# Pre-norm graph layer: layernorm, ReLU, edge messages, segment sum, residual

A Trainium2 kernel in raw Bass, and a series of changes to it. Each change is traced through the code, then its result is given.

The vector engine normalises `x` into `xc`, which is stored to `h_table` and reloaded and split into an fp16 two-part `table`. Source numbers, relative destinations and weights are transposed on the tensor engine through `turn`, so that each edge sits on a partition. The main loop runs over `C` = 125 chunks of 3200 edges, five slots of five 128-edge tiles, once per 64-wide destination window. Slot 4 gets its `h` rows by indirect DMA alone; for the other slots they come partly by indirect DMA and partly by one-hot matmuls into `found`, from which `choose` picks the high digit; `sum_up` multiplies `vals` by the weighted one-hot `sel` into `seg`, and `add_up` adds that to `acc`. Per-slot semaphores counted by `turn_no` order the engines, and a last matmul with `w_cols` plus `x_sb` gives the output.

## The reference

~~~python
import numpy as np
import jax
import jax.numpy as jnp
def _softmax(x, axis=-1):
    return jax.nn.softmax(x, axis=axis)
def _gelu(x):
    return jax.nn.gelu(x, approximate=True)
def _silu(x):
    return jax.nn.silu(x)
def _sigmoid(x):
    return jax.nn.sigmoid(x)
def _layernorm(x, axis=-1, eps=1e-05):
    m = jnp.mean(x, axis=axis, keepdims=True)
    v = jnp.var(x, axis=axis, keepdims=True)
    return (x - m) / jnp.sqrt(v + eps)
def _scatter_add(tgt, idx, src, axis=0):
    return tgt.at[idx].add(src)
def _segment_sum(src, seg, n):
    return jax.ops.segment_sum(src, seg, n)
kernel_name = 'mk_gnn_preln_d1_gnn_r8_0f360e'
def setup_inputs(seed: int=0):
    np.random.seed(seed)
    _w = jnp.asarray
    def _rec_inputs():
        import jax
        import jax.numpy as jnp
        _gk = jax.random.key(seed)
        x = -0.0009044 + 1 * jax.random.normal(jax.random.fold_in(_gk, 1), (12500, 16), jnp.float32)
        src = jax.random.randint(jax.random.fold_in(_gk, 2), (400000,), 0, 12500, jnp.int32)
        dst = jnp.minimum((12500 * jax.random.uniform(jax.random.fold_in(_gk, 3), (400000,)) ** 2.0).astype(jnp.int32), 99999)
        _o = jnp.argsort(dst, stable=True)
        src = src[_o]
        dst = dst[_o]
        edge_attr_64 = -2.32664e-05 + 0.999985 * jax.random.normal(jax.random.fold_in(_gk, 12), (400000, 64), jnp.float32)
        edge_weight1 = jax.random.uniform(jax.random.fold_in(_gk, 13), (400000, 1), jnp.float32, 0.0, 1)
        return (x, src, dst, edge_attr_64, edge_weight1)
    x, src, dst, edge_attr_64, edge_weight1 = _rec_inputs()
    def _L0_gnn_setup():
        import jax, jax.numpy as jnp
        import numpy as np
        N_NODES = 12500
        N_EDGES = 800000
        H = 16
        RF_DIM = 64
        key = jax.random.key(seed)
        ks = jax.random.split(key, 7)
        feat = jax.random.normal(ks[0], (N_NODES, H), dtype=jnp.float32)
        review_feat = jax.random.normal(ks[1], (N_EDGES, RF_DIM), dtype=jnp.float32)
        edge_w = jax.random.uniform(ks[2], (N_EDGES, 1), dtype=jnp.float32)
        src_idx = jax.random.randint(ks[3], (N_EDGES,), 0, N_NODES, dtype=jnp.int32)
        dst_idx = jax.random.randint(ks[4], (N_EDGES,), 0, N_NODES, dtype=jnp.int32)
        b1 = float(np.sqrt(6.0 / (H + H)))
        W_node = jax.random.uniform(ks[5], (H, H), minval=-b1, maxval=b1, dtype=jnp.float32)
        b2 = float(np.sqrt(6.0 / (H + RF_DIM)))
        W_review = jax.random.uniform(ks[6], (H, RF_DIM), minval=-b2, maxval=b2, dtype=jnp.float32)
        return {'feat': feat, 'review_feat': review_feat, 'edge_w': edge_w, 'src_idx': src_idx, 'dst_idx': dst_idx, 'W_node': W_node, 'W_review': W_review}
    _L0_gnn_all = _L0_gnn_setup()
    _L0_gnn_in = {k: v for k, v in _L0_gnn_all.items() if k in ('W_node', 'W_review')}
    del _L0_gnn_all
    return {'x': x, 'src': src, 'dst': dst, 'edge_attr_64': edge_attr_64, 'edge_weight1': edge_weight1, 'L0_gnn_W_node': _L0_gnn_in['W_node'], 'L0_gnn_W_review': _L0_gnn_in['W_review']}
def reference(x, src, dst, edge_attr_64, edge_weight1, L0_gnn_W_node, L0_gnn_W_review):
    import jax
    import jax.numpy as jnp
    def _L0_gnn_ref(feat, review_feat, edge_w, src_idx, dst_idx, W_node, W_review):
        import jax, jax.numpy as jnp
        import numpy as np
        N_NODES = 12500
        N_EDGES = 800000
        H = 16
        RF_DIM = 64
        h = feat @ W_node.T
        rf = review_feat @ W_review.T
        m = (h[src_idx] + rf) * edge_w
        rst = jax.ops.segment_sum(m, dst_idx, num_segments=N_NODES)
        return rst
    h = jnp.maximum(_layernorm(x, axis=-1), 0.0)
    x = x + _L0_gnn_ref(h, edge_attr_64, edge_weight1, src, dst, L0_gnn_W_node, L0_gnn_W_review)
    return x
_drawn_inputs = setup_inputs
def setup_inputs(seed=0):
    import zlib
    import numpy as np
    out = dict(_drawn_inputs(seed))
    spreads = {}
    factors = {}
    for name, (base, spread) in spreads.items():
        noise = np.random.default_rng([zlib.crc32(name.encode()), seed]).standard_normal(out[name].shape)
        drawn = base * np.exp(spread * noise) if base else spread * noise
        out[name] = jnp.asarray(drawn.astype(out[name].dtype))
    for name, factor in factors.items():
        out[name] = (out[name] * factor).astype(out[name].dtype)
    return out
~~~

## The kernel

This version passes the check below.

~~~python
from contextlib import ExitStack
import concourse.bass as bass
from concourse import mybir
ALU = mybir.AluOpType
ACT = mybir.ActivationFunctionType
AX = mybir.AxisListType
F32 = mybir.dt.float32
I32 = mybir.dt.int32
F16 = mybir.dt.float16
P = 128
J = 5
S = 5
T = S * J
GROUP = J * P
CHUNK = S * GROUP
WINDOW = 64
EPS = 1e-5
PE_TILES = (2, 3, 3, 2, 0)
HALVES = ((0, 1), (2, 3))
ORDER = (0, 1, 2, 4, 3)
G = sum(PE_TILES)
FIRST = [sum(PE_TILES[:s]) for s in range(S)]
NBD = 7
NA = 14
DIGIT_B = NA * P
SCALE = 8192.0
def bass_gnn_preln(
    nc: bass.Bass,
    x: bass.AP,
    src: bass.AP,
    dst: bass.AP,
    edge_attr: bass.AP,
    edge_weight: bass.AP,
    w_node: bass.AP,
    w_review: bass.AP,
    out: bass.AP,
):
    N, H = x.shape
    E, R = edge_attr.shape
    F = R + H
    C = E // CHUNK
    NP = N // C
    assert E == C * CHUNK and C <= P and N == C * NP and F <= P
    assert N <= NBD * DIGIT_B and DIGIT_B <= 2048 and NBD * H * max(PE_TILES) <= 512
    NPAD = NBD * DIGIT_B
    h_table = nc.dram_tensor("h_table", (NPAD, H), F32, kind="Internal").ap()
    low_dram = nc.dram_tensor("low_dram", (C, G * P), F16, kind="Internal").ap()
    base_dram = nc.dram_tensor("base_dram", (2, C * S), F32, kind="Internal").ap()
    BANK = 512
    QUAD = 4
    parts = [(k, min(QUAD, T - k)) for k in range(0, T, QUAD)]
    high_parts = [(k, min(QUAD, G - k)) for k in range(0, G, QUAD)]
    NB = BANK // H
    out_parts = [(i, min(NB, NP - i)) for i in range(0, NP, NB)]
    with ExitStack() as ctx:
        def sb(name, shape, dt=F32):
            return ctx.enter_context(nc.sbuf_tensor(name, shape, dt))
        def sem(name):
            return ctx.enter_context(nc.semaphore(name))
        x_sb = sb("x_sb", [C, NP, H])
        xc = sb("xc", [C, NP, H])
        work = sb("work", [P, NP * H])
        sq = work[0:C, :].rearrange("p (i f) -> p i f", f=H)
        h_rows = work[:, 0:NPAD // P * H]
        out_sb = work[0:C, :]
        stat = sb("stat", [C, 4, NP])
        ident = sb("ident", [P, P])
        iota_i = sb("iota_i", [P, WINDOW], I32)
        iota = sb("iota", [P, WINDOW])
        w_rows = sb("w_rows", [H, F])
        w_cols = sb("w_cols", [F, H])
        arena = sb("arena", [P, 3 * CHUNK])
        src_f = arena[0:C, 0:CHUNK]
        dst_f = arena[0:C, CHUNK:2 * CHUNK]
        wgt_f = arena[0:C, 2 * CHUNK:3 * CHUNK]
        src_i = src_f.bitcast(I32)
        dst_i = dst_f.bitcast(I32)
        hot = []
        at = 0
        for groups in HALVES:
            n = P * sum(PE_TILES[s] for s in groups)
            hot.append(arena[:, at:at + NA * n // 2].bitcast(F16).rearrange("p (a n) -> p a n", a=NA))
            at += NA * n // 2
        span = sb("span", [C, 3, S])
        span_row = sb("span_row", [1, 2, C * S])
        reach = sb("reach", [1, 1])
        reach_i = sb("reach_i", [1, 1], I32)
        base_row = sb("base_row", [1, C * S], I32)
        src_t = sb("src_t", [P, C, T], I32)
        rel_t = sb("rel_t", [P, C, T])
        wgt_t = sb("wgt_t", [P, C, T])
        idx = sb("idx", [P, S, J], I32)
        vals = sb("vals", [P, S, J, F])
        hit = sb("hit", [P, S, J, WINDOW], F16)
        sel = sb("sel", [P, S, J, WINDOW])
        pe_src = vals[0:C].rearrange("p s j f -> p (s j f)")[:, 0:G * P]
        pe_cut = sel[0:C].rearrange("p s j w -> p (s j w)")[:, 0:G * P]
        high = sb("high", [C, G * P])
        low = sb("low", [C, G * P], F16)
        low_all = sb("low_all", [P, G * P], F16)
        high_t = sb("high_t", [P, C, G])
        own_i = sb("own_i", [P, NA], I32)
        own = sb("own", [P, NA])
        digit_i = sb("digit_i", [P, NBD], I32)
        digit = sb("digit", [P, NBD])
        table = sb("table", [P, NA, 2, NBD * H], F16)
        zeros = sb("zeros", [P, H])
        pick = sb("pick", [P, G, NBD])
        picked_h = sb("picked_h", [P, 2, max(PE_TILES) * NBD * H])
        acc = sb("acc", [F, N + WINDOW])
        banks = [ctx.enter_context(nc.psum_tensor(f"bank{i}", [P, BANK], F32)) for i in range(8)]
        seg = banks[:S]
        turn = banks[S:]
        found = banks[S:S + 2]
        x_in = sem("x_in")
        src_in = sem("src_in")
        zeros_made = sem("zeros_made")
        zeros_stored = sem("zeros_stored")
        h_back = sem("h_back")
        low_done = sem("low_done")
        high_done = sem("high_done")
        low_stored = sem("low_stored")
        high_placed = sem("high_placed")
        table_done = sem("table_done")
        src_read = sem("src_read")
        low_in = [sem("low_in_a"), sem("low_in_b")]
        hot_in = [sem("hot_in_a"), sem("hot_in_b")]
        found_in = [sem(f"found_in{s}") for s in range(S)]
        masked = [sem(f"masked{s}") for s in range(S)]
        pick_in = sem("pick_in")
        picked = [sem(f"picked{s}") for s in range(S)]
        hit_in = [sem(f"hit_in{s}") for s in range(S)]
        dst_in = sem("dst_in")
        wgt_in = sem("wgt_in")
        w_in = sem("w_in")
        ident_zero = sem("ident_zero")
        ident_done = sem("ident_done")
        iota_made = sem("iota_made")
        chain = sem("chain")
        var_done = sem("var_done")
        std_done = sem("std_done")
        h_done = sem("h_done")
        h_stored = sem("h_stored")
        src_float = sem("src_float")
        rel_done = sem("rel_done")
        span_done = sem("span_done")
        span_out = sem("span_out")
        span_in = sem("span_in")
        reach_done = sem("reach_done")
        turned = sem("turned")
        src_placed = sem("src_placed")
        rel_placed = sem("rel_placed")
        wgt_placed = sem("wgt_placed")
        w_turned = sem("w_turned")
        w_placed = sem("w_placed")
        ea_in = [sem(f"ea_in{s}") for s in range(S)]
        idx_in = [sem(f"idx_in{s}") for s in range(S)]
        h_in = [sem(f"h_in{s}") for s in range(S)]
        sel_in = [sem(f"sel_in{s}") for s in range(S)]
        slot_free = [sem(f"slot_free{s}") for s in range(S)]
        slots_begun = sem("slots_begun")
        acc_step = sem("acc_step")
        shifted = sem("shifted")
        all_added = sem("all_added")
        product = sem("product")
        out_done = sem("out_done")
        out_stored = sem("out_stored")
        block = ctx.enter_context(nc.Block())
        def columns(half):
            start = FIRST[HALVES[half][0]]
            return slice(P * start, P * (start + sum(PE_TILES[s] for s in HALVES[half])))
        def passes_on(eng):
            eng.wait_ge(reach_done, 1)
            far = eng.value_load(reach_i[0:1, 0:1], min_val=0, max_val=N)
            return far // WINDOW + 1
        @block.sync
        def _(sp):
            sp.dma_start(src_i, src.rearrange("(c e) -> c e", c=C)).then_inc(src_in, 16)
            sp.dma_start(x_sb[:], x.rearrange("(p i) f -> p i f", p=C)).then_inc(x_in, 16)
            sp.dma_start(dst_i, dst.rearrange("(c e) -> c e", c=C)).then_inc(dst_in, 16)
            sp.dma_start(wgt_f, edge_weight.rearrange("(c e) o -> c (e o)", c=C)).then_inc(wgt_in, 16)
            sp.dma_start(w_rows[:, 0:R], w_review).then_inc(w_in, 16)
            sp.dma_start(w_rows[:, R:F], w_node).then_inc(w_in, 16)
            sp.wait_ge(h_done, 1)
            sp.dma_start(h_table[0:N, :].rearrange("(p i) f -> p i f", p=C), xc[:]).then_inc(h_stored, 16)
            sp.wait_ge(zeros_made, 1)
            sp.dma_start(h_table[N:NPAD, :], zeros[0:NPAD - N, :]).then_inc(zeros_stored, 16)
            sp.wait_ge(h_stored, 16)
            sp.wait_ge(zeros_stored, 16)
            sp.dma_start(h_rows.rearrange("p (k f) -> p k f", f=H),
                         h_table.rearrange("(k p) f -> p k f", p=P)).then_inc(h_back, 16)
            sp.wait_ge(span_done, 1)
            sp.dma_start(base_dram.rearrange("k (c s) -> c k s", c=C), span[:, 0:2, :]).then_inc(span_out, 16)
            sp.wait_ge(span_out, 16)
            sp.dma_start(span_row[:], base_dram.rearrange("(o k) g -> o k g", o=1)).then_inc(span_in, 16)
            sp.wait_ge(low_done, 1)
            sp.dma_start(low_dram, low[:]).then_inc(low_stored, 16)
            sp.wait_ge(low_stored, 16)
            def load_low(half, chunk):
                cols = columns(half)
                sp.dma_start(low_all[:, cols], low_dram[bass.ds(chunk, 1), cols].to_broadcast([P, cols.stop - cols.start])
                             ).then_inc(low_in[half], 16)
            load_low(0, 0)
            load_low(1, 0)
            loops = passes_on(sp)
            with sp.Fori(0, loops) as ps:
                with sp.Fori(0, C) as c:
                    turn_no = sp.snap(ps * C + c + 1)
                    for s in ORDER:
                        sp.wait_ge(slot_free[s], turn_no)
                        rows = edge_attr[bass.ds(c * CHUNK + s * GROUP, GROUP), :]
                        sp.dma_start(vals[:, s, :, 0:R], rows.rearrange("(p j) f -> p j f", j=J)).then_inc(ea_in[s], 16)
                    next_chunk = sp.snap((c + 1) % C)
                    for half in range(2):
                        sp.wait_ge(hot_in[half], turn_no)
                        load_low(half, next_chunk)
            for half in range(2):
                sp.wait_ge(low_in[half], loops * (C * 16) + 16)
            for n, (i, k) in enumerate(out_parts):
                sp.wait_ge(out_done, n + 1)
                sp.dma_start(out.rearrange("(p i) f -> p (i f)", p=C)[:, i * H:(i + k) * H],
                             out_sb[:, i * H:(i + k) * H]).then_inc(out_stored, 16)
            sp.wait_ge(out_stored, 16 * len(out_parts))
        @block.gpsimd
        def _(pool):
            nc.gpsimd.memset(ident[:], 0.0).then_inc(ident_zero, 1)
            pool.wait_ge(ident_zero, 1)
            nc.gpsimd.affine_select(out=ident[:], in_=ident[:], compare_op=ALU.not_equal, fill=1.0, base=0,
                                    pattern=[[-1, P]], channel_multiplier=1).then_inc(ident_done, 1)
            nc.gpsimd.iota(iota_i[:], pattern=[[1, WINDOW]], base=0, channel_multiplier=0).then_inc(iota_made, 1)
            nc.gpsimd.iota(own_i[:], pattern=[[P, NA]], base=0, channel_multiplier=1).then_inc(iota_made, 1)
            nc.gpsimd.iota(digit_i[:], pattern=[[DIGIT_B, NBD]], base=0, channel_multiplier=0).then_inc(iota_made, 1)
            nc.gpsimd.memset(zeros[:], 0.0).then_inc(zeros_made, 1)
            nc.gpsimd.memset(acc[:], 0.0).then_inc(acc_step, 1)
            loops = passes_on(pool)
            pool.wait_ge(h_stored, 16)
            with pool.Fori(0, loops) as ps:
                with pool.Fori(0, C) as c:
                    turn_no = pool.snap(ps * C + c + 1)
                    for s in ORDER:
                        pool.wait_ge(idx_in[s], turn_no)
                        pool.sem_inc(slots_begun, 1)
                        for j in range(J - PE_TILES[s]):
                            pool.indirect_dma_start(
                                vals[:, s, j, R:F], None, h_table,
                                bass.IndirectOffsetOnAxis(ap=idx[:, s, j:j + 1], axis=0),
                            ).then_inc(h_in[s], 16)
        @block.scalar
        def _(act):
            act.wait_ge(src_in, 16)
            nc.scalar.copy(src_f, src_i).then_inc(src_float, 1)
            act.wait_ge(var_done, 1)
            nc.scalar.activation(stat[:, 2, :], stat[:, 1, :], ACT.Sqrt).then_inc(std_done, 1)
            for n, (k, m) in enumerate(parts):
                act.wait_ge(turned, n + 1)
                nc.scalar.copy(src_t[:, :, k:k + m].rearrange("p c k -> p k c"),
                               turn[n % 3][:, 0:m * C].rearrange("p (k c) -> p k c", c=C)).then_inc(src_placed, 1)
            loops = passes_on(act)
            act.wait_ge(src_placed, len(parts))
            act.wait_ge(wgt_placed, len(parts))
            with act.Fori(0, loops) as ps:
                with act.Fori(0, C) as c:
                    turn_no = act.snap(ps * C + c + 1)
                    for s in ORDER:
                        act.wait_ge(slot_free[s], turn_no)
                        nc.scalar.copy(idx[:, s, :], src_t[:, bass.ds(c, 1), s * J:(s + 1) * J].rearrange("p o j -> p (o j)")
                                       ).then_inc(idx_in[s], 1)
                    for s in ORDER:
                        act.wait_ge(hit_in[s], turn_no)
                        for j in range(J):
                            k = s * J + j
                            made = nc.scalar.activation(sel[:, s, j, :], hit[:, s, j, :], ACT.Copy,
                                                        scale=wgt_t[:, bass.ds(c, 1), k:k + 1].rearrange("p o k -> p (o k)"))
                        made.then_inc(sel_in[s], 1)
        @block.vector
        def _(dve):
            steps = [0]
            def link(ins):
                steps[0] += 1
                ins.then_inc(chain, 1)
                dve.wait_ge(chain, steps[0])
            dve.wait_ge(x_in, 16)
            link(nc.vector.tensor_reduce(stat[:, 0, :], x_sb[:], AX.X, ALU.add))
            link(nc.vector.tensor_scalar(stat[:, 1, :], stat[:, 0, :], 1.0 / H, None, ALU.mult))
            link(nc.vector.tensor_tensor(xc[:], x_sb[:], stat[:, 1, :].unsqueeze(2).to_broadcast([C, NP, H]), ALU.subtract))
            link(nc.vector.tensor_tensor(sq[:], xc[:], xc[:], ALU.mult))
            link(nc.vector.tensor_reduce(stat[:, 0, :], sq[:], AX.X, ALU.add))
            nc.vector.tensor_scalar(stat[:, 1, :], stat[:, 0, :], 1.0 / H, EPS, ALU.mult, ALU.add).then_inc(var_done, 1)
            dve.wait_ge(std_done, 1)
            link(nc.vector.reciprocal(stat[:, 3, :], stat[:, 2, :]))
            nc.vector.scalar_tensor_tensor(out=xc[:], in0=xc[:], scalar=0.0,
                                           in1=stat[:, 3, :].unsqueeze(2).to_broadcast([C, NP, H]),
                                           op0=ALU.max, op1=ALU.mult).then_inc(h_done, 1)
            dve.wait_ge(dst_in, 16)
            link(nc.vector.tensor_scalar(dst_f, dst_i, float(N), None, ALU.min))
            by_group = dst_f.rearrange("c (s e) -> c s e", s=S)
            link(nc.vector.tensor_reduce(span[:, 0, :], by_group, AX.X, ALU.min))
            link(nc.vector.tensor_reduce(span[:, 2, :], by_group, AX.X, ALU.max))
            nc.vector.tensor_tensor(span[:, 1, :], span[:, 2, :], span[:, 0, :], ALU.subtract).then_inc(span_done, 1)
            nc.vector.tensor_tensor(by_group, by_group, span[:, 0, :].unsqueeze(2).to_broadcast([C, S, GROUP]),
                                    ALU.subtract).then_inc(rel_done, 1)
            dve.wait_ge(iota_made, 1)
            link(nc.vector.tensor_copy(iota[:], iota_i[:]))
            dve.wait_ge(src_float, 1)
            tiles = src_f.rearrange("c (s p j) -> c s j p", s=S, j=J)
            for s in range(S):
                if PE_TILES[s]:
                    last = nc.vector.tensor_copy(
                        pe_src[:, FIRST[s] * P:(FIRST[s] + PE_TILES[s]) * P].rearrange("c (g p) -> c g p", p=P),
                        tiles[:, s, J - PE_TILES[s]:J, :])
            last.then_inc(src_read, 1)
            dve.wait_ge(src_read, 1)
            rest = pe_src
            for bit in (4, 2, 1):
                link(nc.vector.tensor_scalar(pe_cut, rest, float(bit * DIGIT_B), float(-bit * DIGIT_B), ALU.is_ge, ALU.mult))
                link(nc.vector.tensor_tensor(high[:], rest, pe_cut, ALU.add))
                rest = high[:]
            nc.vector.tensor_copy(low[:], high[:]).then_inc(low_done, 1)
            nc.vector.tensor_tensor(high[:], pe_src, high[:], ALU.subtract).then_inc(high_done, 1)
            dve.wait_ge(iota_made, 3)
            link(nc.vector.tensor_copy(own[:], own_i[:]))
            link(nc.vector.tensor_copy(digit[:], digit_i[:]))
            dve.wait_ge(h_back, 16)
            by_digit = h_rows.rearrange("p (b a f) -> p a b f", b=NBD, a=NA)
            parts_of = [table[:, :, i, :].rearrange("p a (b f) -> p a b f", f=H) for i in range(2)]
            for a in range(NA):
                last = nc.vector.tensor_scalar(parts_of[0][:, a], by_digit[:, a], SCALE, None, ALU.mult)
            link(last)
            for a in range(NA):
                last = nc.vector.scalar_tensor_tensor(out=parts_of[1][:, a], in0=by_digit[:, a], scalar=SCALE,
                                                      in1=parts_of[0][:, a], op0=ALU.mult, op1=ALU.subtract)
            last.then_inc(table_done, 1)
            for a, (placed, dest) in enumerate(((rel_placed, rel_t), (wgt_placed, wgt_t))):
                for i, (k, m) in enumerate(parts):
                    n = (a + 1) * len(parts) + i
                    dve.wait_ge(turned, n + 1)
                    nc.vector.tensor_copy(dest[:, :, k:k + m].rearrange("p c k -> p k c"),
                                          turn[n % 3][:, 0:m * C].rearrange("p (k c) -> p k c", c=C)).then_inc(placed, 1)
            for i, (k, m) in enumerate(high_parts):
                n = 3 * len(parts) + i
                dve.wait_ge(turned, n + 1)
                nc.vector.tensor_copy(high_t[:, :, k:k + m].rearrange("p c k -> p k c"),
                                      turn[n % 3][:, 0:m * C].rearrange("p (k c) -> p k c", c=C)).then_inc(high_placed, 1)
            dve.wait_ge(w_turned, 1)
            nc.vector.tensor_copy(w_cols[:], turn[0][0:F, 0:H]).then_inc(w_placed, 1)
            dve.wait_ge(span_in, 16)
            link(nc.vector.tensor_copy(base_row[:], span_row[:, 0, :]))
            link(nc.vector.tensor_reduce(reach[:], span_row[:, 1, :], AX.X, ALU.max))
            nc.vector.tensor_copy(reach_i[:], reach[:]).then_inc(reach_done, 1)
            loops = passes_on(dve)
            dve.wait_ge(rel_placed, len(parts))
            dve.wait_ge(wgt_placed, len(parts))
            dve.wait_ge(high_placed, len(high_parts))
            def make_hot(half):
                for a in range(NA):
                    made = nc.vector.tensor_scalar(hot[half][:, a, :], low_all[:, columns(half)], own[:, a:a + 1],
                                                   None, ALU.is_equal)
                made.then_inc(hot_in[half], 1)
            dve.wait_ge(turned, 3 * len(parts) + len(high_parts))
            dve.wait_ge(low_in[0], 16)
            make_hot(0)
            with dve.Fori(0, loops) as ps:
                with dve.Fori(0, C) as c:
                    turn_no = dve.snap(ps * C + c + 1)
                    step = dve.snap((ps * C + c) * S + 1)
                    dve.wait_ge(acc_step, step)
                    nc.vector.tensor_tensor(pick[:], high_t[:, bass.ds(c, 1), :].rearrange("p o g -> p (o g)").unsqueeze(2).to_broadcast([P, G, NBD]),
                                            digit[:].unsqueeze(1).to_broadcast([P, G, NBD]), ALU.is_equal).then_inc(pick_in, 1)
                    for s in ORDER:
                        dve.wait_ge(slot_free[s], turn_no)
                        nc.vector.tensor_tensor(hit[:, s], iota[:].unsqueeze(1).to_broadcast([P, J, WINDOW]),
                                                rel_t[:, bass.ds(c, 1), s * J:(s + 1) * J].rearrange("p o j -> p (o j)").unsqueeze(2).to_broadcast([P, J, WINDOW]),
                                                ALU.is_equal).then_inc(hit_in[s], 1)
                    def choose(s):
                        m = PE_TILES[s]
                        dve.wait_ge(found_in[s], turn_no)
                        dve.wait_ge(pick_in, turn_no)
                        if s >= 2:
                            dve.wait_ge(picked[s - 2], turn_no)
                        nc.vector.scalar_tensor_tensor(
                            out=picked_h[:, s % 2, 0:m * NBD * H].rearrange("p (g b f) -> p g b f", g=m, b=NBD),
                            in0=found[s % 2][:, 0:m * NBD * H].rearrange("p (g b f) -> p g b f", g=m, b=NBD),
                            scalar=1.0 / SCALE,
                            in1=pick[:, FIRST[s]:FIRST[s] + m, :].unsqueeze(3).to_broadcast([P, m, NBD, H]),
                            op0=ALU.mult, op1=ALU.mult).then_inc(masked[s], 1)
                        dve.wait_ge(masked[s], turn_no)
                        nc.vector.tensor_reduce(vals[:, s, J - m:J, R:F],
                                                picked_h[:, s % 2, 0:m * NBD * H].rearrange("p (g b f) -> p g f b", g=m, b=NBD),
                                                AX.X, ALU.add).then_inc(picked[s], 1)
                    def add_up(n):
                        s = ORDER[n]
                        base = dve.value_load(base_row[0:1, bass.ds(c * S + s, 1)], min_val=0, max_val=N)
                        dve.wait_ge(slot_free[s], turn_no + 1)
                        dve.wait_ge(acc_step, step + n)
                        window = acc[:, bass.ds(base, WINDOW)]
                        nc.vector.tensor_tensor(window, window, seg[s][0:F, 0:WINDOW], ALU.add).then_inc(acc_step, 1)
                    dve.wait_ge(low_in[1], turn_no * 16)
                    make_hot(1)
                    choose(0)
                    choose(1)
                    add_up(0)
                    dve.wait_ge(low_in[0], turn_no * 16 + 16)
                    make_hot(0)
                    choose(2)
                    add_up(1)
                    choose(3)
                    add_up(2)
                    add_up(3)
                    add_up(4)
                nc.vector.tensor_scalar(rel_t[:], rel_t[:], float(WINDOW), None, ALU.subtract).then_inc(shifted, 1)
                nc.vector.tensor_scalar(base_row[:], base_row[:], float(WINDOW), float(N), ALU.add, ALU.min).then_inc(shifted, 1)
                dve.wait_ge(shifted, ps * 2 + 2)
            dve.wait_ge(acc_step, loops * (C * S) + 1)
            nc.vector.tensor_copy(reach[:], reach_i[:]).then_inc(all_added, 1)
            for n, (i, k) in enumerate(out_parts):
                dve.wait_ge(product, n + 1)
                nc.vector.tensor_tensor(out_sb[:, i * H:(i + k) * H], x_sb[:, i:i + k, :].rearrange("p i f -> p (i f)"),
                                        seg[n][0:C, 0:k * H], ALU.add).then_inc(out_done, 1)
        @block.tensor
        def _(pe):
            pe.wait_ge(ident_done, 1)
            for s in range(S):
                pe.sem_inc(slot_free[s], 1)
            n = 0
            by_tile = [a.rearrange("c (s p j) -> c s j p", s=S, j=J) for a in (src_f, dst_f, wgt_f)]
            by_tile = [[a[:, k // J, k % J, :] for k in range(T)] for a in by_tile]
            by_tile.append([high[:, g * P:(g + 1) * P] for g in range(G)])
            for tiles, ready, count in zip(by_tile, (src_float, rel_done, wgt_in, high_done), (1, 1, 16, 1)):
                pe.wait_ge(ready, count)
                for k, m in (parts if len(tiles) == T else high_parts):
                    if n >= 3:
                        a, i = divmod(n - 3, len(parts))
                        pe.wait_ge((src_placed, rel_placed, wgt_placed)[a], i + 1)
                    for q in range(m):
                        last = nc.tensor.transpose(turn[n % 3][:, q * C:(q + 1) * C], tiles[k + q], ident[0:C, 0:C])
                    last.then_inc(turned, 1)
                    n += 1
            pe.wait_ge(high_placed, len(high_parts))
            pe.wait_ge(w_in, 32)
            nc.tensor.transpose(turn[0][0:F, 0:H], w_rows[:], ident[0:H, 0:H]).then_inc(w_turned, 1)
            loops = passes_on(pe)
            pe.wait_ge(table_done, 1)
            pe.wait_ge(w_placed, 1)
            with pe.Fori(0, loops) as ps:
                with pe.Fori(0, C) as c:
                    turn_no = pe.snap(ps * C + c + 1)
                    def look_up(s):
                        half = s // 2
                        if s == HALVES[half][0]:
                            pe.wait_ge(hot_in[half], turn_no)
                        for a in range(NA):
                            for g in range(PE_TILES[s]):
                                at = (FIRST[s] + g) * P - columns(half).start
                                for part in range(2):
                                    last = nc.tensor.matmul(found[s % 2][:, g * NBD * H:(g + 1) * NBD * H],
                                                            hot[half][:, a, at:at + P], table[:, a, part, :],
                                                            start=(a == 0 and g == 0 and part == 0),
                                                            stop=(a == NA - 1 and part == 1), skip_group_check=True)
                        last.then_inc(found_in[s], 1)
                    def sum_up(s):
                        pe.wait_ge(sel_in[s], turn_no)
                        pe.wait_ge(ea_in[s], turn_no * 16)
                        pe.wait_ge(h_in[s], turn_no * (16 * (J - PE_TILES[s])))
                        if PE_TILES[s]:
                            pe.wait_ge(picked[s], turn_no)
                        for j in range(J):
                            last = nc.tensor.matmul(seg[s][0:F, 0:WINDOW], vals[:, s, j, :], sel[:, s, j, :],
                                                    start=(j == 0), stop=(j == J - 1))
                        last.then_inc(slot_free[s], 1)
                    look_up(0)
                    look_up(1)
                    sum_up(0)
                    look_up(2)
                    sum_up(1)
                    look_up(3)
                    sum_up(2)
                    sum_up(4)
                    sum_up(3)
            pe.wait_ge(all_added, 1)
            by_rest = acc[:, 0:N].rearrange("f (p i) -> f i p", i=NP)
            for n, (i, k) in enumerate(out_parts):
                for q in range(k):
                    last = nc.tensor.matmul(seg[n][0:C, q * H:(q + 1) * H], by_rest[:, i + q, :], w_cols[:],
                                            start=True, stop=True)
                last.then_inc(product, 1)
_INS = ["x", "src", "dst", "edge_attr_64", "edge_weight1", "L0_gnn_W_node", "L0_gnn_W_review"]
_OUTS = [((12500, 16), "float32")]
def kernel(**inputs):
    import numpy as _np
    import concourse.bacc as _bacc
    from concourse import mybir as _mybir
    from concourse.bass_utils import run_bass_kernel_spmd as _run
    nc = _bacc.Bacc("TRN2", target_bir_lowering=False, num_devices=1)
    arrays, args = {}, []
    for name in _INS:
        a = _np.ascontiguousarray(inputs[name])
        arrays[f"in_{name}_dram"] = a
        args.append(nc.dram_tensor(f"in_{name}_dram", a.shape, _mybir.dt.from_np(a.dtype), kind="ExternalInput").ap())
    for i, (shape, dtype) in enumerate(_OUTS):
        dt = _mybir.dt.from_np(_np.dtype(dtype))
        args.append(nc.dram_tensor(f"out_{i}_dram", shape, dt, kind="ExternalOutput").ap())
    bass_gnn_preln(nc, *args)
    r = _run(nc, [arrays], core_ids=[0])
    got = tuple(r.results[0][f"out_{i}_dram"] for i in range(len(_OUTS)))
    return got[0]
~~~

## The check

Each version is built for the chip and then run in the instruction-level simulator with its race detector on. The run must end, and the outputs must be finite and agree with the reference within bounds. A version can fail by a data race (a PSUM bank conflict among them), a semaphore race, a deadlock, NaN or inf, wrong values, a read of memory that it has not written, or a refusal by the build. The simulator fills memory that was never written with NaN and refuses most reads of bytes that still belong to an earlier tile.

## Change 1, to the kernel above

~~~diff
--- before.py
+++ after.py
@@ -108,10 +108,10 @@
         pick = sb("pick", [P, G, NBD])
         picked_h = sb("picked_h", [P, 2, max(PE_TILES) * NBD * H])
         acc = sb("acc", [F, N + WINDOW])
-        banks = [ctx.enter_context(nc.psum_tensor(f"bank{i}", [P, BANK], F32)) for i in range(8)]
-        seg = banks[:S]
-        turn = banks[S:]
-        found = banks[S:S + 2]
+        banks = [ctx.enter_context(nc.psum_tensor(f"bank{i}", [P, BANK], F32)) for i in range(4)]
+        seg = [banks[0], banks[1], banks[2], banks[3], banks[0][:, BANK // 2:BANK]]
+        found = [ctx.enter_context(nc.psum_tensor(f"found{i}", [P, 2 * BANK], F32)) for i in range(2)]
+        turn = [found[0][:, 0:BANK], found[0][:, BANK:2 * BANK], found[1][:, 0:BANK]]
         x_in = sem("x_in")
         src_in = sem("src_in")
         zeros_made = sem("zeros_made")
~~~

The change keeps four single-bank `seg` tensors, places `seg[4]` in the upper half of `banks[0]`, makes each `found` tensor two banks wide and lays the `turn` buffers over `found`. Two things are to be checked: whether `seg[0]` and `seg[4]` keep their sums and accesses apart within one bank, and whether every read of `turn` is finished before `look_up` writes `found`.

`sum_up(0)` writes columns 0:64 of `banks[0]` and `sum_up(4)` writes columns 256:320. The Trainium skill's page "PSUM — Partial Sum Buffer" says that a starting matmul clears written-bits over the whole bank but no data, and that matmuls complete in program order. Each sum's five matmuls are consecutive, so neither group is open when the other starts. `sum_up(4)` follows `sum_up(2)`, which waits for `picked[2]`; the strict FIFO vector queue holds `choose(2)` behind `add_up(0)`, so `seg[0]` has been read. The next chunk's `sum_up(0)` waits for `sel_in[0]`, fed by a `hit` issued after `dve.wait_ge(acc_step, step)`, which covers all five additions. After the loop the output matmuls wait for `all_added`. Accesses to the shared bank never meet.

The transposes fill 24 `turn` groups of up to 500 columns, each inside one bank. Group 9 waits for `src_placed` at 7, group 23 for `wgt_placed` at 7, then come `high_placed` at 3 and `pe.wait_ge(w_placed, 1)`. Every copy out of `turn` is therefore complete before `look_up` first writes `found`.

Verdict: it passes the check.

Result: the version passed the check.

## Change 2, on top of change 1

~~~diff
--- before.py
+++ after.py
@@ -20,8 +20,9 @@
 ORDER = (0, 1, 2, 4, 3)
 G = sum(PE_TILES)
 FIRST = [sum(PE_TILES[:s]) for s in range(S)]
-NBD = 7
-NA = 14
+NBD = 14
+NA = 7
+FOUND = 256
 DIGIT_B = NA * P
 SCALE = 8192.0
 def bass_gnn_preln(
@@ -41,7 +42,7 @@
     C = E // CHUNK
     NP = N // C
     assert E == C * CHUNK and C <= P and N == C * NP and F <= P
-    assert N <= NBD * DIGIT_B and DIGIT_B <= 2048 and NBD * H * max(PE_TILES) <= 512
+    assert N <= NBD * DIGIT_B and DIGIT_B <= 2048 and NBD * H <= FOUND
     NPAD = NBD * DIGIT_B
     h_table = nc.dram_tensor("h_table", (NPAD, H), F32, kind="Internal").ap()
     low_dram = nc.dram_tensor("low_dram", (C, G * P), F16, kind="Internal").ap()
@@ -311,7 +312,7 @@
             last.then_inc(src_read, 1)
             dve.wait_ge(src_read, 1)
             rest = pe_src
-            for bit in (4, 2, 1):
+            for bit in (8, 4, 2, 1):
                 link(nc.vector.tensor_scalar(pe_cut, rest, float(bit * DIGIT_B), float(-bit * DIGIT_B), ALU.is_ge, ALU.mult))
                 link(nc.vector.tensor_tensor(high[:], rest, pe_cut, ALU.add))
                 rest = high[:]
@@ -379,7 +380,7 @@
                             dve.wait_ge(picked[s - 2], turn_no)
                         nc.vector.scalar_tensor_tensor(
                             out=picked_h[:, s % 2, 0:m * NBD * H].rearrange("p (g b f) -> p g b f", g=m, b=NBD),
-                            in0=found[s % 2][:, 0:m * NBD * H].rearrange("p (g b f) -> p g b f", g=m, b=NBD),
+                            in0=found[s % 2][:].rearrange("p (g n) -> p g n", n=FOUND)[:, 0:m, 0:NBD * H].rearrange("p g (b f) -> p g b f", b=NBD),
                             scalar=1.0 / SCALE,
                             in1=pick[:, FIRST[s]:FIRST[s] + m, :].unsqueeze(3).to_broadcast([P, m, NBD, H]),
                             op0=ALU.mult, op1=ALU.mult).then_inc(masked[s], 1)
@@ -394,9 +395,9 @@
                         dve.wait_ge(acc_step, step + n)
                         window = acc[:, bass.ds(base, WINDOW)]
                         nc.vector.tensor_tensor(window, window, seg[s][0:F, 0:WINDOW], ALU.add).then_inc(acc_step, 1)
+                    choose(0)
                     dve.wait_ge(low_in[1], turn_no * 16)
                     make_hot(1)
-                    choose(0)
                     choose(1)
                     add_up(0)
                     dve.wait_ge(low_in[0], turn_no * 16 + 16)
@@ -452,9 +453,9 @@
                             for g in range(PE_TILES[s]):
                                 at = (FIRST[s] + g) * P - columns(half).start
                                 for part in range(2):
-                                    last = nc.tensor.matmul(found[s % 2][:, g * NBD * H:(g + 1) * NBD * H],
+                                    last = nc.tensor.matmul(found[s % 2][:, g * FOUND:g * FOUND + NBD * H],
                                                             hot[half][:, a, at:at + P], table[:, a, part, :],
-                                                            start=(a == 0 and g == 0 and part == 0),
+                                                            start=(a == 0 and g % 2 == 0 and part == 0),
                                                             stop=(a == NA - 1 and part == 1), skip_group_check=True)
                         last.then_inc(found_in[s], 1)
                     def sum_up(s):
~~~

The change splits node numbers into 14 high digits and 7 row blocks, spaces each tile's `found` columns by `FOUND`, and moves `choose(0)` ahead of `make_hot(1)`. Two things are to be checked: whether `start` clears each bank of `found` once, before any sum it must keep, and whether `choose(0)` can get `found_in[0]` without anything `make_hot(1)` produces.

Each tile of a lookup takes 224 columns at `g * FOUND`, so tiles 0 and 1 lie in the first bank of `found` and tile 2 at 512:736 in the second. At `a == 0` the start flag is set for tile 0, part 0, and for tile 2, part 0. The Trainium skill's page "PSUM — Partial Sum Buffer" says that a matmul without the flag overwrites where the bit is clear, so tile 1 overwrites first and adds afterwards. No bank is cleared twice in one lookup, and `choose` reads the same strides. The digits agree: 14 * 896 = 12544 covers 12500 nodes, and the four steps remove up to 15 * 896, which leaves a remainder below 896.

`choose(0)` waits for `found_in[0]` and `pick_in`. `look_up(0)` opens the tensor engine's chunk and waits for `hot_in[0]`, which `make_hot(0)` raised before the loop or in the preceding chunk. `make_hot(1)` raises `hot_in[1]`, which the tensor engine awaits first in `look_up(2)`. `choose(0)` therefore waits on nothing queued behind it.

Verdict: it passes the check.

Result: the version passed the check.

## Change 3, on top of change 2

~~~diff
--- before.py
+++ after.py
@@ -15,7 +15,7 @@
 CHUNK = S * GROUP
 WINDOW = 64
 EPS = 1e-5
-PE_TILES = (2, 3, 3, 2, 0)
+PE_TILES = (2, 3, 2, 2, 0)
 HALVES = ((0, 1), (2, 3))
 ORDER = (0, 1, 2, 4, 3)
 G = sum(PE_TILES)
@@ -380,7 +380,7 @@
                             dve.wait_ge(picked[s - 2], turn_no)
                         nc.vector.scalar_tensor_tensor(
                             out=picked_h[:, s % 2, 0:m * NBD * H].rearrange("p (g b f) -> p g b f", g=m, b=NBD),
-                            in0=found[s % 2][:].rearrange("p (g n) -> p g n", n=FOUND)[:, 0:m, 0:NBD * H].rearrange("p g (b f) -> p g b f", b=NBD),
+                            in0=found[s % 2][:, 0:m * NBD * H].rearrange("p (g b f) -> p g b f", g=m, b=NBD),
                             scalar=1.0 / SCALE,
                             in1=pick[:, FIRST[s]:FIRST[s] + m, :].unsqueeze(3).to_broadcast([P, m, NBD, H]),
                             op0=ALU.mult, op1=ALU.mult).then_inc(masked[s], 1)
~~~

The change moves one tile of slot 2 from the matrix lookup to the gather and makes `choose` read `found` as one run of `m * NBD * H` columns. Two things are to be checked: whether the `h_in[2]` count awaited in `sum_up` matches the gathers issued, and whether the columns `choose` reads are those `look_up` writes for every tile.

The gather loop for slot 2 now issues `J - PE_TILES[s]` = 3 DMAs, 48 increments per turn, and `sum_up` waits for `turn_no * (16 * (J - PE_TILES[s]))`, also 48 per turn. Tiles 0 to 2 are gathered and `choose` fills 3 and 4, so the count holds.

`look_up` still writes 224 columns per tile at `g * FOUND`. For slot 1, with three tiles, that is 0:224, 256:480 and 512:736 of `found[1]`. `choose(1)` now reads one run, 0:672. The only earlier writer of this tensor is `turn[2]`, which is `found[1][:, 0:BANK]` and receives at most 4 * 125 = 500 columns. Columns 500:512 have no writer at all, and `choose(1)` reads them in the first chunk.

`choose(0)` runs earlier and is also wrong: its second tile is taken from 224:448 instead of 256:480. Columns 224:256 of `found[0]` hold leftovers of the transposes, so that read only yields false values. The first read of unwritten memory is the one of `found[1]`.

Verdict: it reads memory that it has not written, or goes out of bounds.

Result: the version read memory that it had not written, or went out of bounds.

~~~text
RuntimeError: Attempt to read data for psum tensor found1 (id: 6) accessed memory that's partially uninitialized
~~~

## Change 4, on top of change 2

~~~diff
--- before.py
+++ after.py
@@ -15,7 +15,7 @@
 CHUNK = S * GROUP
 WINDOW = 64
 EPS = 1e-5
-PE_TILES = (2, 3, 3, 2, 0)
+PE_TILES = (2, 3, 2, 2, 0)
 HALVES = ((0, 1), (2, 3))
 ORDER = (0, 1, 2, 4, 3)
 G = sum(PE_TILES)
@@ -312,7 +312,7 @@
             last.then_inc(src_read, 1)
             dve.wait_ge(src_read, 1)
             rest = pe_src
-            for bit in (8, 4, 2, 1):
+            for bit in (4, 2, 1):
                 link(nc.vector.tensor_scalar(pe_cut, rest, float(bit * DIGIT_B), float(-bit * DIGIT_B), ALU.is_ge, ALU.mult))
                 link(nc.vector.tensor_tensor(high[:], rest, pe_cut, ALU.add))
                 rest = high[:]
~~~

The change gives slot 2 two looked-up tiles in place of three and drops the step for bit 8 from the loop that reduces `pe_src` to `high`. Two things are to be checked: whether the gathers for slot 2 agree with the `h_in[2]` wait in `sum_up`, and whether the remaining steps bring every source number in `high` below `DIGIT_B`.

Slot 2 gathers `J - PE_TILES[s]` = 3 tiles, 48 increments of `h_in[2]` per turn, and `sum_up` waits for 48 per turn. `choose(2)` fills tiles 3 and 4. That place holds.

`DIGIT_B` is 7 * 128 = 896 and source numbers run to 12499. The steps for 4, 2 and 1 subtract at most 7 * 896 = 6272. A source of 7168 or more therefore keeps a remainder of at least 896; 12499 keeps 6227. That remainder is copied to `low`, while `own` holds only `a * 128 + p`, 0 to 895. fp16 rounding of the larger remainders cannot bring them under 896.

For such an edge `make_hot` yields zero in all seven blocks, so its row of `found` is zero in every digit. `high` becomes 6272, `pick` selects digit 7, and `choose` writes a zero `h` row. 5332 of the 12500 possible sources are hit, in 9 of every 25 tiles. Their node terms are missing from `acc`, and the output is wrong.

Verdict: it gives wrong values.

Result: the version gave wrong values.

~~~text
output 0 (12500, 16): relative error 1.678e-01 (under 2e-2 is asked for); farthest at (0, 7): -1518.0357666015625 for -1808.5064697265625
~~~
